# A change to a kernel

A Trainium2 kernel in Tile for eight cores. Each change is traced through the code before it is run; then its result is given, and at the end why.

## The inputs

From the reference program:

~~~python
kernel_name = 'mk_adaln_d1_jaxref_r8_479349'
_drawn_inputs = setup_float32
def setup_float32(seed: int=0):
    np.random.seed(seed)
    _w = jnp.asarray
    def _L0_attn_setup():
        import jax, jax.numpy as jnp
        import numpy as np
        B, S, H = (4, 256, 256)
        key = jax.random.key(0)
        k1, k2, k3 = jax.random.split(key, 3)
        xav_qkv = float(np.sqrt(6.0 / (H + 3 * H)))
        xav_out = float(np.sqrt(6.0 / (H + H)))
        return {'hidden_states': jax.random.normal(k1, (B, S, H), dtype=jnp.float32), 'w_qkv': jax.random.uniform(k2, (3 * H, H), minval=-xav_qkv, maxval=xav_qkv, dtype=jnp.float32), 'b_qkv': jnp.zeros((3 * H,), dtype=jnp.float32), 'w_out': jax.random.uniform(k3, (H, H), minval=-xav_out, maxval=xav_out, dtype=jnp.float32), 'b_out': jnp.zeros((H,), dtype=jnp.float32)}
    _L0_attn_in = _L0_attn_setup()
    def _L0_ffn_setup():
        import jax, jax.numpy as jnp
        import numpy as np
        GROUP_SIZE = 64
        def ternary_quant(w_fp32, g=GROUP_SIZE):
            w = w_fp32.astype(jnp.bfloat16)
            w_g = w.reshape(-1, g)
            scale = jnp.clip(jnp.mean(jnp.abs(w_g), axis=-1, keepdims=True), 1e-08, None)
            q = jnp.clip(jnp.round(w_g / scale), -1, 1)
            w_hat = (q * scale).reshape(w.shape)
            return w + jax.lax.stop_gradient(w_hat - w)
        def rms_norm(x):
            eps = jnp.finfo(x.dtype).eps.astype(jnp.float32)
            xf = x.astype(jnp.float32)
            inv = jax.lax.rsqrt(jnp.mean(xf * xf, axis=-1, keepdims=True) + eps)
            return (xf * inv).astype(x.dtype)
        key = jax.random.key(0)
        k1, k2, k3 = jax.random.split(key, 3)
        B, S, D = (2, 256, 256)
        H = 4 * D
        x = jax.random.normal(k1, (B, S, D), dtype=jnp.float32).astype(jnp.bfloat16)
        w_gate_up = jax.random.normal(k2, (2 * H, D), dtype=jnp.float32) * 0.02
        w_proj = jax.random.normal(k3, (D, H), dtype=jnp.float32) * 0.02
        return {'x': x, 'w_gate_up': w_gate_up, 'w_proj': w_proj}
    _L0_ffn_in = _L0_ffn_setup()
    _L0_c = _w((lambda *s: np.random.randn(*s).astype(np.float32) * 0.05)(2, 256))
    _L0_wmod = _w((lambda *s: np.random.randn(*s).astype(np.float32) * 0.05)(256, 6 * 256) * 256 ** (-0.5))
    _d = {'L0_attn_hidden_states': _L0_attn_in['hidden_states'], 'L0_attn_w_qkv': _L0_attn_in['w_qkv'], 'L0_attn_b_qkv': _L0_attn_in['b_qkv'], 'L0_attn_w_out': _L0_attn_in['w_out'], 'L0_attn_b_out': _L0_attn_in['b_out'], 'L0_ffn_w_gate_up': _L0_ffn_in['w_gate_up'], 'L0_ffn_w_proj': _L0_ffn_in['w_proj'], 'L0_c': _L0_c, 'L0_wmod': _L0_wmod}
    _x0 = _d['L0_attn_hidden_states']
    _d['L0_attn_hidden_states'] = jax.random.normal(jax.random.fold_in(jax.random.key(0), 1), (2, 512, 256), dtype=_x0.dtype)
    del _x0
    return _d
def setup_float32(seed=0):
    import zlib
    import numpy as np
    out = dict(_drawn_inputs(seed))
    spreads = {'L0_attn_b_qkv': (0.0, 0.333), 'L0_attn_b_out': (0.0, 0.338)}
    factors = {}
    for name, (base, spread) in spreads.items():
        noise = np.random.default_rng([zlib.crc32(name.encode()), seed]).standard_normal(out[name].shape)
        drawn = base * np.exp(spread * noise) if base else spread * noise
        out[name] = jnp.asarray(drawn.astype(out[name].dtype))
    for name, factor in factors.items():
        out[name] = (out[name] * factor).astype(out[name].dtype)
    return out
def setup_inputs():
    return {k: jnp.asarray(v).astype(jnp.bfloat16) for k, v in setup_float32(0).items()}
~~~

## The kernel

This version passes the check below.

~~~python
import concourse.bass as bass
from concourse import mybir
from concourse.masks import make_identity
BF = mybir.dt.bfloat16
F32 = mybir.dt.float32
I16 = mybir.dt.int16
ALU = mybir.AluOpType
AF = mybir.ActivationFunctionType
X = mybir.AxisListType.X
E = mybir.EngineType
def input_shard_spec():
    return {
        "L0_attn_hidden_states": ("core_a", None, None),
        "L0_c": ("core_a", None),
        "L0_ffn_w_gate_up": (("core_a", "core_b", "hbm"), None),
        "L0_ffn_w_proj": (None, ("core_a", "core_b", "hbm")),
    }
def kernel(tc, ins, outs):
    nc = tc.nc
    x, c = ins["L0_attn_hidden_states"], ins["L0_c"]
    wqkv, bqkv = ins["L0_attn_w_qkv"], ins["L0_attn_b_qkv"]
    wout, bout = ins["L0_attn_w_out"], ins["L0_attn_b_out"]
    wgu, wpj, wmod = ins["L0_ffn_w_gate_up"], ins["L0_ffn_w_proj"], ins["L0_wmod"]
    out = outs[0]
    T, V_, S_, G_, Y_ = nc.tensor, nc.vector, nc.scalar, nc.gpsimd, nc.sync
    with (
        tc.sbuf_pool(name="sb", bufs=1) as sb,
        tc.psum_pool(name="ps", bufs=7) as pp,
        tc.psum_pool(name="dps", bufs=1) as dp,
    ):
        def bank(dt=F32):
            return pp.tile([128, 512 if dt == F32 else 1024], dt, name="bk", tag="bk")
        def t(shape, dt, name):
            return sb.tile(shape, dt, name=name)
        x_all = t([128, 4, 256], BF, "x_all")
        wn = t([128, 768], BF, "wn")
        cT = t([128, 2], BF, "cT")
        wm = t([128, 2, 1536], BF, "wm")
        wq = t([128, 6, 256], BF, "wq")
        wo = t([128, 2, 256], BF, "wo")
        brow = t([8, 128], BF, "brow")
        bq = t([128, 8], BF, "bq")
        ident = t([128, 128], BF, "ident")
        ones = t([128, 128], BF, "ones")
        epst = t([128, 2], F32, "epst")
        bones = t([128, 128], BF, "bones")
        dmy = t([128, 512], BF, "dmy")
        dps = dp.tile([128, 512], F32, name="dps")
        def warm(n, w=512):
            for _ in range(n):
                T.matmul(dps[:, 0:w], lhsT=dmy[:, 0:128], rhs=dmy[:, 0:w], start=True, stop=True)
        wmr = wmod[:, :].rearrange("(k p) n -> p k n", p=128)
        wqr = wqkv[:, :].rearrange("(j p) d -> p j d", p=128)
        xr = x[0, :, :].rearrange("(t p) d -> p t d", p=128)
        with tc.manual_schedule(engines={E.PE, E.DVE, E.Activation, E.Pool, E.SP}):
            Y_.dma_start(out=x_all[:, 0:2, :], in_=xr[:, 0:2, :])
            S_.dma_start(out=x_all[:, 2:4, :], in_=xr[:, 2:4, :])
            Y_.dma_start(out=cT[:], in_=c[0, :].rearrange("(k p) -> p k", p=128))
            S_.dma_start(out=wq[:, 0:4, :], in_=wqr[:, 0:4, :])
            Y_.dma_start(out=wm[:, :, 0:512], in_=wmr[:, :, 0:512])
            Y_.dma_start(out=wn[:, 0:512].rearrange("p (a d) -> p a d", a=2), in_=wgu[:, :].rearrange("(a p) d -> p a d", p=128))
            Y_.dma_start(out=wm[:, :, 512:768], in_=wmr[:, :, 512:768])
            Y_.dma_start(out=wo[:], in_=wout[:, :].rearrange("(j p) d -> p j d", p=128))
            Y_.dma_start(out=wq[:, 4:6, :], in_=wqr[:, 4:6, :])
            Y_.dma_start(out=wn[:, 512:768].rearrange("p (a d) -> p a d", a=2), in_=wpj[:, :].rearrange("(a p) d -> p a d", p=128))
            Y_.dma_start(out=wm[:, :, 768:1536], in_=wmr[:, :, 768:1536])
            S_.preload_act_table_set("natural_log_exp_and_others")
            V_.memset(dmy[:], 0.0)
            V_.memset(ones[:], 1.0)
            V_.memset(bones[:], 0.0)
            V_.memset(bones[0:64, 0:64], 1.0)
            V_.memset(bones[64:128, 64:128], 1.0)
            make_identity(nc, ident[:])
            G_.dma_start(out=brow[0:6, :], in_=bqkv[:].rearrange("(k p) -> k p", p=128))
            G_.dma_start(out=brow[6:8, :], in_=bout[:].rearrange("(k p) -> k p", p=128))
            G_.memset(epst[:, 0:1], 1e-5)
            G_.memset(epst[:, 1:2], 1.1920928955078125e-07)
            pid_pe = T.partition_id()
            pid_v = V_.partition_id()
            warm(5)
            upb = bank(BF)
            T.transpose(upb[:, 0:8], brow[:, :], ident[0:8, 0:8])
            st = t([128, 4, 6], F32, "st")
            mv = t([128, 4, 2], F32, "mv")
            rs = t([128, 4], F32, "rs")
            n1 = t([128, 4, 256], BF, "n1")
            ce = t([128, 2], F32, "ce")
            sc = t([128, 2], BF, "sc")
            V_.bn_stats(st[:, 0, :], x_all[:, 0, :])
            V_.bn_stats(st[:, 1, :], x_all[:, 1, :])
            V_.bn_aggr(mv[:, 0, :], st[:, 0, :])
            V_.bn_aggr(mv[:, 1, :], st[:, 1, :])
            S_.activation(ce[:], cT[:], AF.Exp, scale=-1.0)
            S_.activation(ce[:], ce[:], AF.Ln, bias=1.0)
            S_.activation(ce[:], ce[:], AF.Exp, scale=-1.0)
            G_.tensor_tensor(sc[:], ce[:], cT[:], ALU.mult)
            V_.bn_stats(st[:, 2, :], x_all[:, 2, :])
            V_.bn_stats(st[:, 3, :], x_all[:, 3, :])
            V_.bn_aggr(mv[:, 2, :], st[:, 2, :])
            V_.bn_aggr(mv[:, 3, :], st[:, 3, :])
            V_.tensor_copy(bq[:], upb[:, 0:8])
            for h in range(2):
                S_.activation(rs[:, 2 * h:2 * h + 2], mv[:, 2 * h:2 * h + 2, 1], AF.Ln, bias=epst[:, 0:1])
                S_.activation(rs[:, 2 * h:2 * h + 2], rs[:, 2 * h:2 * h + 2], AF.Exp, scale=-0.5)
            ap_ = bank()
            for m in range(2):
                for k in range(2):
                    T.matmul(ap_[:, m * 256:(m + 1) * 256], lhsT=wq[:, k, m * 128:(m + 1) * 128], rhs=wq[:, 2 + k, :], start=k == 0, stop=k == 1)
            As = t([128, 2, 256], BF, "As")
            S_.copy(As[:], ap_[:].rearrange("p (m d) -> p m d", m=2))
            up_ = bank()
            for m in range(2):
                for k in range(2):
                    T.matmul(up_[:, m:m + 1], lhsT=wq[:, 2 + k, m * 128:(m + 1) * 128], rhs=bq[:, k:k + 1], start=k == 0, stop=k == 1)
            tp = bank(BF)
            for i in range(4):
                V_.tensor_scalar(n1[:, i, :], x_all[:, i, :], mv[:, i, 0:1], rs[:, i:i + 1], ALU.subtract, ALU.mult)
            def ntr(i):
                for k in range(2):
                    T.transpose(tp[:, k * 512 + i * 128:k * 512 + (i + 1) * 128], n1[:, i, k * 128:(k + 1) * 128], ident[:])
            ntr(0)
            ntr(1)
            md = t([128, 2, 6], F32, "md")
            gg = t([128, 2, 2], F32, "gg")
            gs = t([128, 2, 2], F32, "gs")
            gm = t([128, 2, 2], F32, "gm")
            def mod(b, lo, hi):
                mp = bank()
                for j in range(lo, hi):
                    J = b * 6 + j
                    for k in range(2):
                        T.matmul(mp[:, j:j + 1], lhsT=wm[:, k, J * 128:(J + 1) * 128], rhs=sc[:, k:k + 1], start=k == 0, stop=k == 1 and j not in (2, 3))
                    if j in (2, 3):
                        T.matmul(mp[:, j:j + 1], lhsT=ones[0:1, :], rhs=ones[0:1, 0:1], start=False, stop=True)
                return mp
            mp0 = mod(0, 0, 4)
            absw = t([128, 768], BF, "absw")
            sgn = t([128, 768], BF, "sgn")
            sT = t([128, 768], BF, "sT")
            cmp = t([128, 768], BF, "cmp")
            wsh = t([128, 768], BF, "wsh")
            tqg = bank(BF)
            for a in range(2):
                for k in range(2):
                    T.transpose(tqg[:, k * 256 + a * 128:k * 256 + (a + 1) * 128], wn[:, a * 256 + k * 128:a * 256 + (k + 1) * 128], ident[:])
            ntr(2)
            ntr(3)
            V_.tensor_copy(md[:, 0, 0:4], mp0[:, 0:4])
            mpg = mod(0, 4, 6)
            S_.activation(absw[:, 0:512], tqg[:, 0:512], AF.Abs)
            hq = t([128, 2, 128], BF, "hq")
            hT = t([128, 2, 512], BF, "hT")
            def mkhq(k):
                V_.tensor_scalar(hq[:, k, :], tp[:, bass.ds((pid_v % 4) * 128 + k * 512, 128)], md[:, 0, 2 + k:3 + k], md[:, 0, k:k + 1], ALU.mult, ALU.add)
            us = t([128, 2], F32, "us")
            dga = t([128, 2, 128], BF, "dga")
            g0 = md[:, 0, 4:6]
            V_.tensor_copy(us[:], up_[:, 0:2])
            mkhq(0)
            V_.tensor_copy(g0, mpg[:, 4:6])
            mkhq(1)
            V_.scalar_tensor_tensor(gm[:, 0, :], g0, -1.0, g0, ALU.mult, ALU.max)
            V_.tensor_scalar(gs[:, 0, :], g0, 0.0, 2.0, ALU.is_ge, ALU.mult)
            V_.tensor_scalar(gm[:, 0, :], gm[:, 0, :], 0.25, None, ALU.max)
            V_.scalar_tensor_tensor(gg[:, 0, :], gs[:, 0, :], -1.0, gm[:, 0, :], ALU.add, ALU.mult)
            for k in range(2):
                V_.tensor_scalar(dga[:, k, :], ident[:], gg[:, 0, k:k + 1], None, ALU.mult)
            for k in range(2):
                S_.activation(hT[:, k, :], tp[:, k * 512:(k + 1) * 512], AF.Identity, scale=md[:, 0, 2 + k:3 + k], bias=md[:, 0, k:k + 1])
            ssg = bank()
            T.matmul(ssg[:], lhsT=bones[:], rhs=absw[:, 0:512], start=True, stop=True)
            qp = bank()
            for m in range(2):
                for k in range(2):
                    T.matmul(qp[:, m * 128:(m + 1) * 128], lhsT=As[:, k, m * 128:(m + 1) * 128], rhs=hq[:, k, :], start=k == 0, stop=k == 1)
            qT = t([128, 2, 128], BF, "qT")
            for m in range(2):
                V_.tensor_scalar(qT[:, m, :], qp[:, m * 128:(m + 1) * 128], us[:, m:m + 1], 0.0625, ALU.add, ALU.mult)
            V_.tensor_scalar(sT[:, 0:512], ssg[:], 1.0 / 64, 1e-8, ALU.mult, ALU.max)
            warm(1)
            wtp = bank()
            for j in range(2):
                for k in range(2):
                    T.matmul(wtp[:, k * 256 + j * 128:k * 256 + (j + 1) * 128], lhsT=wo[:, j, k * 128:(k + 1) * 128], rhs=dga[:, j, :], start=True, stop=True)
            woT = t([128, 2, 256], BF, "woT")
            S_.copy(woT[:], wtp[:, 0:512].rearrange("p (k o) -> p k o", k=2))
            S_.activation(sgn[:, 0:512], tqg[:, 0:512], AF.Sign)
            sp_ = bank()
            for k in range(2):
                T.matmul(sp_[:], lhsT=qT[:, k, :], rhs=hT[:, k, :], start=k == 0, stop=k == 1)
            nm = t([128, 1], F32, "nm")
            V_.tensor_reduce(nm[:], sp_[:], X, ALU.max, negate=True)
            V_.scalar_tensor_tensor(cmp[:, 0:512], sT[:, 0:512], 0.5, absw[:, 0:512], ALU.mult, ALU.is_lt)
            V_.tensor_tensor(cmp[:, 0:512], cmp[:, 0:512], sgn[:, 0:512], ALU.mult)
            V_.tensor_tensor(wsh[:, 0:512], cmp[:, 0:512], sT[:, 0:512], ALU.mult)
            bp_ = bank()
            for m in range(2):
                for k in range(2):
                    T.matmul(bp_[:, m * 256:(m + 1) * 256], lhsT=wq[:, 4 + k, m * 128:(m + 1) * 128], rhs=woT[:, k, :], start=k == 0, stop=k == 1)
            Bs = t([128, 2, 256], BF, "Bs")
            S_.copy(Bs[:], bp_[:].rearrange("p (m d) -> p m d", m=2))
            mp1 = mod(1, 0, 6)
            S_.copy(md[:, 1, :], mp1[:, 0:6])
            warm(1)
            Vv = t([128, 4, 256], BF, "Vv")
            def vmm(h):
                vp = bank()
                for i in (0, 1):
                    for k in range(2):
                        T.matmul(vp[:, i * 256:(i + 1) * 256], lhsT=hT[:, k, (2 * h + i) * 128:(2 * h + i + 1) * 128], rhs=Bs[:, k, :], start=k == 0, stop=k == 1)
                return vp
            P = t([128, 512], BF, "P")
            sm = t([128, 1], F32, "sm")
            S_.activation(P[:], sp_[:], AF.Exp, bias=nm[:], accum_out=sm[:])
            v0 = vmm(0)
            v1 = vmm(1)
            S_.copy(Vv[:, 0:2, :], v0[:].rearrange("p (i d) -> p i d", i=2))
            S_.copy(Vv[:, 2:4, :], v1[:].rearrange("p (i d) -> p i d", i=2))
            ptp = bank(BF)
            for i in range(4):
                T.transpose(ptp[:, i * 128:(i + 1) * 128], P[:, i * 128:(i + 1) * 128], ident[:])
            PT = t([128, 512], BF, "PT")
            V_.tensor_copy(PT[:], ptp[:, 0:512])
            rsum = t([128, 1], F32, "rsum")
            V_.reciprocal(rsum[:], sm[:])
            bb = bank()
            for k in range(2):
                T.matmul(bb[:, 0:256], lhsT=bq[:, 4 + k:5 + k].broadcast_to([128, 128]), rhs=woT[:, k, :], start=k == 0, stop=False)
            for k in range(2):
                T.matmul(bb[:, k * 128:(k + 1) * 128], lhsT=bq[:, 6 + k:7 + k].broadcast_to([128, 128]), rhs=dga[:, k, :], start=False, stop=False)
            T.matmul(bb[:, 0:256], lhsT=ident[:], rhs=x_all[:].rearrange("p t d -> p (t d)")[:, bass.ds((pid_pe % 4) * 256, 256)], start=False, stop=True)
            xb = t([128, 256], F32, "xb")
            S_.copy(xb[:], bb[:, 0:256])
            op_ = bank()
            for i in range(4):
                T.matmul(op_[:, 0:256], lhsT=PT[:, i * 128:(i + 1) * 128], rhs=Vv[:, i, :], start=i == 0, stop=i == 3)
            x2 = t([128, 256], F32, "x2")
            tq2 = bank(BF)
            for a in range(2):
                T.transpose(tq2[:, a * 128:(a + 1) * 128], wn[:, 512 + a * 128:512 + (a + 1) * 128], ident[:])
            S_.activation(absw[:, 512:768], tq2[:, 0:256], AF.Abs)
            S_.activation(sgn[:, 512:768], tq2[:, 0:256], AF.Sign)
            ss2 = bank()
            T.matmul(ss2[:, 0:256], lhsT=bones[:], rhs=absw[:, 512:768], start=True, stop=True)
            V_.scalar_tensor_tensor(x2[:], op_[:, 0:256], rsum[:], xb[:], ALU.mult, ALU.add)
            st2 = t([128, 6], F32, "st2")
            mv2 = t([128, 2], F32, "mv2")
            rs2 = t([128, 1], F32, "rs2")
            n2 = t([128, 256], BF, "n2")
            V_.bn_stats(st2[:], x2[:])
            V_.bn_aggr(mv2[:], st2[:])
            V_.tensor_scalar(sT[:, 512:768], ss2[:, 0:256], 1.0 / 64, 1e-8, ALU.mult, ALU.max)
            V_.scalar_tensor_tensor(cmp[:, 512:768], sT[:, 512:768], 0.5, absw[:, 512:768], ALU.mult, ALU.is_lt)
            S_.activation(rs2[:], mv2[:, 1:2], AF.Ln, bias=epst[:, 0:1])
            S_.activation(rs2[:], rs2[:], AF.Exp, scale=-0.5)
            S_.preload_act_table_set("silu_and_others")
            V_.tensor_scalar(n2[:], x2[:], mv2[:, 0:1], rs2[:], ALU.subtract, ALU.mult)
            V_.tensor_tensor(cmp[:, 512:768], cmp[:, 512:768], sgn[:, 512:768], ALU.mult)
            V_.tensor_tensor(wsh[:, 512:768], cmp[:, 512:768], sT[:, 512:768], ALU.mult)
            wallg = t([128, 8, 512], BF, "wallg")
            wallp = t([128, 8, 256], BF, "wallp")
            dgb = t([128, 2, 128], BF, "dgb")
            g1 = md[:, 1, 4:6]
            G_.tensor_scalar(gs[:, 1, :], g1, 0.0, 2.0, ALU.is_ge, ALU.mult)
            with tc.collective(replica_groups=[list(range(8))], shared_outs=[wallg[:], wallp[:]], sems=2) as cc:
                r0, r1 = cc.sems
                i0 = cc.remote_dma_broadcast_einops(wallg[:], wsh[:, 0:512], remote_sem=r0, repeat="R p f -> S p R f")
                G_.tensor_scalar(gs[:, 1, :], gs[:, 1, :], -1.0, None, ALU.add)
                G_.tensor_tensor(gg[:, 1, :], g1, gs[:, 1, :], ALU.mult)
                G_.tensor_scalar(gg[:, 1, :], gg[:, 1, :], 0.25, None, ALU.max)
                G_.tensor_tensor(gg[:, 1, :], gg[:, 1, :], gs[:, 1, :], ALU.mult)
                for k in range(2):
                    G_.tensor_scalar(dgb[:, k, :], ident[:], gg[:, 1, k:k + 1], None, ALU.mult)
                i1 = cc.remote_dma_broadcast_einops(wallp[:], wsh[:, 512:768], remote_sem=r1, repeat="R p f -> S p R f")
                cc.wait_inc(r0, i0, acquire=[wallg[:]])
                cc.wait_inc(r1, i1, acquire=[wallp[:]])
            warm(5)
            gbp = bank()
            T.matmul(gbp[:, 0:256], lhsT=ones[:], rhs=dgb[:].rearrange("p a d -> p (a d)"), start=True, stop=True)
            GB = t([128, 256], F32, "GB")
            t2 = bank(BF)
            for k in range(2):
                T.transpose(t2[:, k * 128:(k + 1) * 128], n2[:, k * 128:(k + 1) * 128], ident[:])
            h2T = t([128, 2, 128], BF, "h2T")
            for k in range(2):
                V_.tensor_scalar(h2T[:, k, :], t2[:, k * 128:(k + 1) * 128], md[:, 1, 2 + k:3 + k], md[:, 1, k:k + 1], ALU.mult, ALU.add)
            hid = t([128, 8, 128], BF, "hid")
            sg = t([128, 8, 128], F32, "sg")
            def gu(base, q):
                pt = bank()
                for j in (2 * q, 2 * q + 1):
                    for k in range(2):
                        T.matmul(pt[:, (j % 2) * 128:(j % 2 + 1) * 128], lhsT=wallg[:, base + j // 2, k * 256 + (j % 2) * 128:k * 256 + (j % 2 + 1) * 128], rhs=h2T[:, k, :], start=k == 0, stop=k == 1)
                return pt
            def pv(z):
                return z[:, 0:256].rearrange("p (j t) -> p j t", j=2)
            def act(q, gp, up):
                sl = slice(2 * q, 2 * q + 2)
                S_.activation(sg[:, sl, :], pv(gp), AF.Silu)
                V_.tensor_tensor(hid[:, sl, :], sg[:, sl, :], pv(up), ALU.mult)
            def ymm(q):
                for j in (2 * q, 2 * q + 1):
                    T.matmul(ssp[:, 0:128], lhsT=hid[:, j, :], rhs=hid[:, j, :], start=j == 0, stop=j == 7)
                for j in (2 * q, 2 * q + 1):
                    T.matmul(yy[:, 0:256], lhsT=hid[:, j, :], rhs=wallp[:, j, :], start=j == 0, stop=j == 7)
            gb0 = gu(0, 0), gu(4, 0)
            act(0, *gb0)
            gb1 = gu(0, 1), gu(4, 1)
            act(1, *gb1)
            S_.copy(GB[:], gbp[:, 0:256])
            yy, ssp = bank(), bank()
            gb2 = gu(0, 2), gu(4, 2)
            act(2, *gb2)
            gb3 = gu(0, 3), gu(4, 3)
            act(3, *gb3)
            S_.preload_act_table_set("natural_log_exp_and_others")
            for q in range(4):
                ymm(q)
            dsc = t([128, 128], F32, "dsc")
            ms = t([128, 1], F32, "ms")
            V_.scalar_tensor_tensor(dsc[:], ssp[:, 0:128], 1.0, ident[:], ALU.mult, ALU.mult, accum_out=ms[:])
            rr = t([128, 1], F32, "rr")
            S_.activation(rr[:], ms[:], AF.Ln, bias=epst[:, 1:2], scale=1.0 / 1024)
            S_.activation(rr[:], rr[:], AF.Exp, scale=-0.5)
            yt = t([128, 256], F32, "yt")
            V_.tensor_tensor(yt[:], yy[:, 0:256], GB[:], ALU.mult)
            yo = t([128, 256], BF, "yo")
            V_.scalar_tensor_tensor(yo[:], yt[:], rr[:], x2[:], ALU.mult, ALU.add)
        yall = sb.tile([128, 8, 256], BF, name="yall")
        with tc.collective(replica_groups=[list(range(8))], shared_outs=[yall[:]], sems=1) as cc:
            (recv,) = cc.sems
            inc = cc.remote_dma_broadcast_einops(yall[:], yo[:], remote_sem=recv, repeat="R p f -> S p R f")
            cc.wait_inc(recv, inc, acquire=[yall[:]])
        nc.sync.dma_start(out=out[:, :, :].rearrange("b (r p) d -> p (b r) d", p=128), in_=yall[:])
~~~

## The check

Each version is built for the chip and then run in the instruction-level simulator with its race detector on. The run must end, and the outputs must be finite and agree with the reference within bounds. A version can fail by a data race, a semaphore race, a deadlock, NaN or inf, wrong values, a read of memory that it has not written, or a refusal by the build. The simulator fills memory that was never written with NaN and refuses most reads of bytes that still belong to an earlier tile. Tile gives a tile its slot at its first write; tiles of one tag take their slots in the order in which the code first writes them, while other ready work may be reordered; a deadlock over slots is found when the kernel is built.

## Change 1, to the kernel above

~~~diff
--- before.py
+++ after.py
@@ -1,5 +1,6 @@
 import concourse.bass as bass
 from concourse import mybir
+from concourse.libnrt import PhysicalAddress, get_dma_mask_from_physical, logical_to_physical_core_id
 from concourse.masks import make_identity
 BF = mybir.dt.bfloat16
 F32 = mybir.dt.float32
@@ -329,6 +330,12 @@
         yall = sb.tile([128, 8, 256], BF, name="yall")
         with tc.collective(replica_groups=[list(range(8))], shared_outs=[yall[:]], sems=1) as cc:
             (recv,) = cc.sems
-            inc = cc.remote_dma_broadcast_einops(yall[:], yo[:], remote_sem=recv, repeat="R p f -> S p R f")
-            cc.wait_inc(recv, inc, acquire=[yall[:]])
+            for arm in tc.SwitchCoreId([E.Pool], n=256):
+                rank = arm.logical % 8
+                phys = [logical_to_physical_core_id(arm.logical - rank + r, arm.node_id_4, trn_type="TRN2") for r in range(8)]
+                masks = [get_dma_mask_from_physical(p, phys[0]) for p in phys]
+                to = PhysicalAddress.from_phys(phys[0], node_id=arm.node_id_4)
+                cc.remote_dma(yall[:, rank, :], yo[:], remote_sem=recv, pid=to.pnc, routing_id=to.rid, dma_engine_mask=masks[rank])
+                if rank == 0:
+                    cc.wait_inc(recv, sum(bin(m).count("1") for m in masks), acquire=[yall[:]])
         nc.sync.dma_start(out=out[:, :, :].rearrange("b (r p) d -> p (b r) d", p=128), in_=yall[:])
~~~

### Trace

1. The hunks, in order.
   - Hunk 1 imports `PhysicalAddress`, `get_dma_mask_from_physical` and `logical_to_physical_core_id`. It touches no memory.
   - Hunk 2 replaces one broadcast of `yo` into `yall` and one `cc.wait_inc` with a `tc.SwitchCoreId([E.Pool], n=256)`. Each arm issues one `cc.remote_dma` into `yall[:, rank, :]` of the core at `phys[0]`, and `cc.wait_inc(recv, ...)` sits under `if rank == 0`. It touches the SBUF tile `yall` (128 x 8 x 256 bf16) and the semaphore `recv`. The final `nc.sync.dma_start` is unchanged.

2. Destination arithmetic. `arm.logical` is a Python number per arm, so `rank = arm.logical % 8`.
   - Arm 0: rank 0, and `phys` covers logical 0 to 7.
   - Arm 3: rank 3, base 3 - 3 = 0, same `phys`.
   - Arm 7: rank 7, same `phys`.
   - Arm 8: rank 0, with base 8.

   In a group of eight, the target is always `phys[0]`, the core of rank 0. Sender r writes `yall[:, r, :]`, 128 x 256 bf16, the same shape as `yo`. Does any slot collide? Slots 0 to 7 are disjoint 512-byte ranges per partition, so no two senders overlap.

3. The order of ranks against the reference. The old pattern `"R p f -> S p R f"` put sender R in `yall[:, R, :]`, and the new index puts sender `rank` there. The output view `(b r) p` therefore keeps its order on rank 0, provided logical order is group order; `list(range(8))` supports that.

4. The semaphore on rank 0. The senders use `masks[0]` to `masks[7]`, each computed with `phys[0]` as destination, and the wait expects the sum of their popcounts. Does this total match what arrives? The senders' masks and the sum come from the same list, so the two agree if each selected engine posts one increment. The Trainium skill says a participating engine's last descriptor is a +1 strongly ordered write landing after that engine's data, and that only the full count means all data has landed. How `remote_dma` counts a masked transfer is in a builder line not printed. Nothing printed contradicts the total, and a wait for the whole sum has no partial-fill ambiguity between senders.

5. The wait on ranks 1 to 7. `if rank == 0` is resolved at build time, so arms 1 to 7 contain a send and no wait. No write targets `recv` on those cores, so a wait there would have hung. Leaving it out prevents that hang, and the cores proceed.

6. Who writes `yall` on ranks 1 to 7? Its printed writers are as follows.
   - `sb.tile([128, 8, 256], BF, name="yall")` writes nothing.
   - There is no memset of `yall`.
   - `cc.remote_dma(yall[:, rank, :], ...)` names the tile, but `pid=to.pnc, routing_id=to.rid` sends the bytes to rank 0, including when the sender is rank 3 or 7.

   In the old code the `S` axis delivered to every core. Now 8 of 8 slots arrive on core 0, and 0 of 8 arrive on each of the other seven.

7. Who reads `yall` on ranks 1 to 7? The unchanged line `nc.sync.dma_start(out=out[...], in_=yall[:])` stands outside the switch and carries no rank test, so every core runs it. On rank 3 it moves all 8 x 256 columns of never-written SBUF to `out`. Could these bytes be an earlier tile's? Pool `sb` has `bufs=1` and each named tile has its own slot, so they are unwritten bytes, which the simulator holds as NaN. The copy is a plain DMA of bf16 to bf16, so NaN reaches that core's `out`.

8. Could those outputs be ignored? The printed check asks that the outputs be finite and agree. No printed line gives an output split or limits the comparison to rank 0. If only rank 0's copy were read, steps 2 to 4 leave a complete result. That is the main route to a pass.

9. Legality. The switch runs on Pool alone, and the send reads SBUF and writes SBUF, so no PSUM is touched. `yo` is written by VectorE before the collective, and Tile tracks that read. A builder rule on a wait placed in one arm only is not printed.

10. Weighing. On every schedule, seven cores copy never-written `yall` into `out`. The read itself is of unwritten bytes, but the visible symptom is NaN in the output, because the simulator refuses only bytes of an earlier tile. The hand-made count and the arm-local wait are lesser risks. The forecast is NaN, with a pass possible only if the replicas are not compared.

Verdict before the run: it produces NaN or inf (chance of passing: 36 in 100).

### Result

The version read memory that it had not written, or went out of bounds.

~~~text
concourse.bass_interp.WorkerFailure: Worker process crashed during simulation: 2 (exit code 1), 3 (exit code 1), 4 (exit code 1), 6 (exit code 1), 7 (exit code 1), 8 (exit code 1)
Worker 2 raised RuntimeError: Attempt to read data for sbuf tensor yall_476 (id: 66) accessed memory that's uninitialized
(The other workers' errors are in this exception's `raised`, and on stderr.)
~~~

## Why change 1 failed

Another version passed the same check. Against the failing version:

~~~diff
--- before.py
+++ after.py
@@ -50,6 +50,7 @@
         def warm(n, w=512):
             for _ in range(n):
                 T.matmul(dps[:, 0:w], lhsT=dmy[:, 0:128], rhs=dmy[:, 0:w], start=True, stop=True)
+        yall = t([128, 8, 256], BF, "yall")
         wmr = wmod[:, :].rearrange("(k p) n -> p k n", p=128)
         wqr = wqkv[:, :].rearrange("(j p) d -> p j d", p=128)
         xr = x[0, :, :].rearrange("(t p) d -> p t d", p=128)
@@ -75,6 +76,7 @@
             G_.dma_start(out=brow[0:6, :], in_=bqkv[:].rearrange("(k p) -> k p", p=128))
             G_.dma_start(out=brow[6:8, :], in_=bout[:].rearrange("(k p) -> k p", p=128))
             G_.memset(epst[:, 0:1], 1e-5)
+            G_.memset(yall[:], 0.0)
             G_.memset(epst[:, 1:2], 1.1920928955078125e-07)
             pid_pe = T.partition_id()
             pid_v = V_.partition_id()
@@ -327,7 +329,6 @@
             V_.tensor_tensor(yt[:], yy[:, 0:256], GB[:], ALU.mult)
             yo = t([128, 256], BF, "yo")
             V_.scalar_tensor_tensor(yo[:], yt[:], rr[:], x2[:], ALU.mult, ALU.add)
-        yall = sb.tile([128, 8, 256], BF, name="yall")
         with tc.collective(replica_groups=[list(range(8))], shared_outs=[yall[:]], sems=1) as cc:
             (recv,) = cc.sems
             for arm in tc.SwitchCoreId([E.Pool], n=256):
~~~

The rule is in the message: the simulator stops most reads of an SBUF tensor that was never written, this DMA's among them.

The old `repeat="R p f -> S p R f"` broadcast was a push that filled all eight slots of `yall` on every core, which protected the same read there. The new `cc.remote_dma(yall[:, rank, :], ...)` sends all eight slices to `phys[0]`, the rank 0 core. Elsewhere nothing writes `yall`. Yet `nc.sync.dma_start(out=..., in_=yall[:])` stands after the switch and runs on every core. The join pads `recv` on arms without `cc.wait_inc`, so the read is not held for ever; it starts on unwritten bytes. The message names `yall_476`, which fixes the tensor; this DMA is the reader, as no other line of the printed kernel reads `yall`.

The repair declares `yall` early, adds `G_.memset(yall[:], 0.0)` and drops the late `sb.tile`. That silences the check: by the code, ranks 1 to 7 then store zeros, and the version passes, so their copies are likely not compared. On a chip (not run) the DMA would copy leftover bytes into outputs that likely do not count, while rank 0's is complete. If so, only the checker objects.

The trace in hindsight. The real cause was found, in steps 6 and 7, but the symptom was misnamed. Step 7's "NaN reaches that core's `out`" is false: the read itself was refused. Step 10's "the simulator refuses only bytes of an earlier tile" is false: the message shows it refusing uninitialized memory too. Step 8's "main route to a pass", which step 10 repeats, was closed for the same reason: the refusal comes at the read, whether or not the replicas are compared.

Step 4 rested on an unprinted builder line, and step 8 left open whether the replicas are compared. The passing version keeps the same sends and count with zeros on seven cores, so it supports the count and suggests those copies do not matter. The code predicts seven faulting cores; the message lists six workers, leaving out 1 and 5, and says neither which worker is rank 0 nor why a seventh is missing.

To carry over. When a broadcast becomes a gather onto one core, check every later read of the receive buffer that still runs on all cores, and find who writes those bytes on the cores that no longer receive.
